# A change to a kernel

A Trainium2 kernel in Tile for eight cores. Each change is traced through the code before it is run; then its result is given, and at the end why.

## The inputs

From the reference program:

~~~python
kernel_name = 'mk_adj_resnorm_d2_adj_r2_647bff'
_drawn_inputs = setup_float32
def setup_float32(seed: int=0):
    np.random.seed(seed)
    _w = jnp.asarray
    def _rec_inputs():
        import jax
        import jax.numpy as jnp
        _gk = jax.random.key(0)
        x = -0.0002928 + 1 * jax.random.normal(jax.random.fold_in(_gk, 1), (2048, 512), jnp.float32)
        _w = (1.0 + jnp.arange(2048, dtype=jnp.float32)) ** (-0.5)
        _w = _w / _w.mean()
        _pij = jnp.clip(0.0078125 * _w[:, None] * _w[None, :], 0.0, 1.0)
        _a = jax.random.uniform(jax.random.fold_in(_gk, 2), (2048, 2048)) < _pij
        _af = _a.astype(jnp.float32)
        adj = _af
        return (x, adj)
    x, adj = _rec_inputs()
    def _L0_gnn_setup():
        import jax, jax.numpy as jnp
        import numpy as np
        N = 2048
        D_IN = 512
        H = 16
        DH = D_IN // H
        ALPHA = 0.2
        MASK_VAL = -65500.0
        key = jax.random.key(0)
        ks = jax.random.split(key, 7)
        x = jax.random.normal(ks[0], (N, D_IN), dtype=jnp.float32)
        adj = jax.random.randint(ks[1], (N, N), 0, 2).astype(jnp.float32)
        s = 1.0 / np.sqrt(D_IN)
        W_seq = jax.random.normal(ks[2], (D_IN, D_IN), dtype=jnp.float32) * s
        a1 = jax.random.normal(ks[3], (DH,), dtype=jnp.float32) / np.sqrt(DH)
        a2 = jax.random.normal(ks[4], (DH,), dtype=jnp.float32) / np.sqrt(DH)
        W_out = jax.random.normal(ks[5], (D_IN, D_IN), dtype=jnp.float32) * s
        b_out = jax.random.normal(ks[6], (D_IN,), dtype=jnp.float32) * 0.01
        return {'x': x, 'adj': adj, 'W_seq': W_seq, 'a1': a1, 'a2': a2, 'W_out': W_out, 'b_out': b_out}
    _L0_gnn_all = _L0_gnn_setup()
    _L0_gnn_in = {k: v for k, v in _L0_gnn_all.items() if k in ('W_seq', 'a1', 'a2', 'W_out', 'b_out')}
    del _L0_gnn_all
    def _L1_gnn_setup():
        import jax, jax.numpy as jnp
        import numpy as np
        N = 4096
        D = 512
        def adjacent_mat(adj):
            adj = adj + jnp.eye(adj.shape[0], dtype=adj.dtype)
            deg = jnp.sum(adj, axis=1)
            dinv = jnp.where(deg > 0, deg ** (-0.5), 0.0).astype(adj.dtype)
            return dinv[:, None] * adj * dinv[None, :]
        key = jax.random.key(0)
        k1, k2 = jax.random.split(key)
        x = jax.random.normal(k1, (N, D), dtype=jnp.float32)
        Coefficient2 = 1e-08 * jnp.ones((N, N), dtype=jnp.float32)
        A = jax.random.uniform(k2, (N, N), dtype=jnp.float32)
        return {'x': x, 'Coefficient2': Coefficient2, 'A': A}
    _L1_gnn_all = _L1_gnn_setup()
    _L1_gnn_in = {k: v for k, v in _L1_gnn_all.items() if k in ()}
    del _L1_gnn_all
    return {'x': x, 'adj': adj, 'L0_gnn_W_seq': _L0_gnn_in['W_seq'], 'L0_gnn_a1': _L0_gnn_in['a1'], 'L0_gnn_a2': _L0_gnn_in['a2'], 'L0_gnn_W_out': _L0_gnn_in['W_out'], 'L0_gnn_b_out': _L0_gnn_in['b_out']}
def setup_float32(seed=0):
    import zlib
    import numpy as np
    out = dict(_drawn_inputs(seed))
    spreads = {}
    factors = {}
    for name, (base, spread) in spreads.items():
        noise = np.random.default_rng([zlib.crc32(name.encode()), seed]).standard_normal(out[name].shape)
        drawn = base * np.exp(spread * noise) if base else spread * noise
        out[name] = jnp.asarray(drawn.astype(out[name].dtype))
    for name, factor in factors.items():
        out[name] = (out[name] * factor).astype(out[name].dtype)
    return out
def setup_inputs():
    return {k: jnp.asarray(v).astype(jnp.bfloat16) for k, v in setup_float32(0).items()}
~~~

## The kernel

This version passes the check below.

~~~python
from concourse import bass, mybir
from concourse.masks import make_identity
from concourse.replica_groups import get_cc_xor_peer_info
AF = mybir.ActivationFunctionType
OP = mybir.AluOpType
BF = mybir.dt.bfloat16
F32 = mybir.dt.float32
AX = mybir.AxisListType
GROUPS = [list(range(8))]
H = 16
NB = 8
NZ = 6
NX = H - NZ
LIM = 36.0
LSH = 46
OC, OG, OS = 0, NX, NX + NZ
OM = OS + 16
OW = OM + 2
OV = OW + 8
PA = OV + 16 * NZ
PB = 16 * NX
MASK = -65500.0
def input_shard_spec():
    rows = (("core_a", "core_b", "hbm"), None)
    return {"x": rows, "adj": rows}
def kernel(tc, ins, outs):
    nc = tc.nc
    with (
        tc.sbuf_pool(name="big", bufs=1) as big,
        tc.sbuf_pool(name="rot", bufs=3) as rot,
        tc.psum_pool(name="acc", bufs=1) as accp,
        tc.psum_pool(name="wrk", bufs=3) as wrk,
    ):
        ET = mybir.EngineType
        with tc.manual_schedule(engines={ET.PE, ET.Activation, ET.DVE, ET.Pool, ET.SP}):
            body(tc, nc, ins, outs[0], big, rot, accp, wrk)
def body(tc, nc, ins, out, big, rot, accp, wrk):
    x, adj = ins["x"], ins["adj"]
    W, a1, a2 = ins["L0_gnn_W_seq"], ins["L0_gnn_a1"], ins["L0_gnn_a2"]
    Wo, bo = ins["L0_gnn_W_out"], ins["L0_gnn_b_out"]
    V_, A_, P_, T_, G_ = nc.vector, nc.scalar, nc.gpsimd, nc.tensor, nc.sync
    def W1(shape, dt=F32):
        return wrk.tile(shape, dt, name="ps", tag="w")
    A_.preload_act_table_set("natural_log_exp_and_others")
    x_sb = big.tile([128, 2, 512], BF, name="x_sb")
    w_sb = big.tile([128, 4, 512], BF, name="w_sb", tag="w_sb")
    adjn = big.tile([128, 2, 2048], BF, name="adjn", tag="adjn")
    wo_sb = big.tile([128, 4, 512], BF, name="wo_sb")
    bo_sb = big.tile([1, 512], BF, name="bo_sb")
    arow = big.tile([1, 2, 32], BF, name="arow")
    for c, eng in enumerate((G_, A_)):
        eng.dma_start(out=w_sb[:, :, c * 256 : c * 256 + 256], in_=W.rearrange("(t p) f -> p t f", p=128)[:, :, c * 256 : c * 256 + 256])
    for b in range(2):
        G_.dma_start(out=x_sb[:, b, :], in_=x.rearrange("(b p) f -> p b f", p=128)[:, b, :])
    for b in range(2):
        G_.dma_start(out=adjn[:, b, :], in_=adj.rearrange("(b p) f -> p b f", p=128)[:, b, :])
    G_.dma_start(out=bo_sb[:], in_=bo[:].unsqueeze(0))
    G_.dma_start(out=wo_sb[:], in_=Wo.rearrange("(t p) f -> p t f", p=128))
    ones = big.tile([128, 512], BF, name="ones")
    V_.memset(ones[:], 1.0)
    ident = big.tile([128, 128], BF, name="ident")
    make_identity(nc, ident[:])
    P_.dma_start(out=arow[:, 0, :], in_=a1[:].unsqueeze(0))
    P_.dma_start(out=arow[:, 1, :], in_=a2[:].unsqueeze(0))
    bm = big.tile([128, 4, 16], F32, name="bm")
    V_.memset(bm[:], 0.0)
    for q in range(4):
        V_.memset(bm[32 * q : 32 * q + 32, :, :].rearrange("p t (u v) -> p t u v", u=4)[:, 0:1, 0, q : q + 1], 1.0)
        for t in range(1, 4):
            V_.memset(bm[32 * q : 32 * q + 32, t, 4 * t + q : 4 * t + q + 1], 1.0)
    epst = big.tile([128, 1], F32, name="epst")
    V_.memset(epst[:], 1e-5)
    onef = big.tile([128, 1], F32, name="onef")
    V_.memset(onef[:], 1.0 / 32.0)
    selx = big.tile([128, 2, 4, 32], mybir.dt.float32r, name="selx")
    V_.memset(selx[:].bitcast(F32), 0.0)
    V_.tensor_copy(selx[64:80].rearrange("p g q d -> p (g q) d")[:, 0:NZ, :], ident[64:80, 64 : 64 + NZ].unsqueeze(2).to_broadcast([16, NZ, 32]))
    misc = accp.tile([128, 512], F32, name="misc", tag="m")
    def warm(n, misc=misc):
        for _ in range(n):
            T_.matmul(misc[:], ones[:, 0:128], ones[:], start=True, stop=True, skip_group_check=True)
    warm(7)
    arep = big.tile([1, 2, 4, 32], BF, name="arep")
    WT = big.tile([128, 4, 512], BF, name="WT", tag="WT")
    xT = big.tile([128, 4, 256], BF, name="xT", tag="xT")
    def wtr(m, ps):
        for t in range(4):
            T_.transpose(ps[:, t, :], w_sb[:, t, m * 128 : m * 128 + 128], ident[:])
        dst = WT[:, m, :].rearrange("p (t f) -> p t f", t=4)
        if m % 2 == 0:
            V_.tensor_copy(dst, ps[:])
        else:
            A_.activation(dst, ps[:], AF.Copy)
    wtr(0, W1([128, 4, 128], BF))
    wtr(1, accp.tile([128, 4, 128], BF, name="wt1", tag="a0"))
    V_.tensor_copy(arep[:], arow[:].unsqueeze(2).to_broadcast([1, 2, 4, 32]))
    av_ps = accp.tile([128, 2], F32, name="av_ps", tag="a1")
    for s in range(2):
        T_.matmul(av_ps[:, s : s + 1], arep[:, s].rearrange("p q d -> p (q d)"), ones[0:1, 0:1], start=True, stop=True, skip_group_check=True)
    avf = big.tile([128, 2], F32, name="avf")
    V_.tensor_copy(avf[:], av_ps[:])
    ablk = big.tile([128, 4, 2, 16], BF, name="ablk")
    for s in range(2):
        V_.tensor_scalar(out=ablk[:, :, s, :], in0=bm[:], scalar1=avf[:, s : s + 1], scalar2=None, op0=OP.mult)
    wtr(2, W1([128, 4, 128], BF))
    wtr(3, accp.tile([128, 4, 128], BF, name="wt3", tag="m"))
    for b in range(2):
        ps = W1([128, 4, 128], BF)
        for t in range(4):
            T_.transpose(ps[:, t, :], x_sb[:, b, t * 128 : t * 128 + 128], ident[:])
        if b == 0:
            V_.tensor_copy(xT[:, :, 0:128], ps[:])
        else:
            A_.activation(xT[:, :, 128:256], ps[:], AF.Copy)
    wa_ps = W1([128, 4, 32])
    for t in range(4):
        for m in range(4):
            T_.matmul(wa_ps[:, t, :], WT[:, m, t * 128 : t * 128 + 128], ablk[:, m].rearrange("p s h -> p (s h)"), start=(m == 0), stop=(m == 3))
    Wa = big.tile([128, 4, 32], BF, name="Wa")
    V_.tensor_copy(Wa[:], wa_ps[:])
    seq_ps = [accp.tile([128, 512], F32, name=f"seq{b}", tag=f"a{2 + b}") for b in range(2)]
    def seq_mm(b, lo=0, hi=4):
        for t in range(lo, hi):
            T_.matmul(seq_ps[b][:], xT[:, t, b * 128 : b * 128 + 128], w_sb[:, t, :], start=(t == 0), stop=(t == 3))
    seq_mm(0, 0, 2)
    s_ps = accp.tile([128, 2, 2, 16], F32, name="s_ps", tag="a0")
    for b in range(2):
        for t in range(4):
            T_.matmul(s_ps[:, b].rearrange("p s h -> p (s h)"), xT[:, t, b * 128 : b * 128 + 128], Wa[:, t, :], start=(t == 0), stop=(t == 3))
    seq_mm(0, 2, 4)
    sT_ps = accp.tile([16, 256], F32, name="sT_ps", tag="a1")
    for t in range(4):
        T_.matmul(sT_ps[:], Wa[:, t, 0:16], xT[:, t, :], start=(t == 0), stop=(t == 3))
    seq_mm(1)
    pa32 = big.tile([128, 2, PA], F32, name="pa32")
    pb32 = big.tile([128, 2, PB], F32, name="pb32")
    V_.memset(pa32[:, :, OM + 1 : OM + 2], 0.0)
    pa = pa32[:].rearrange("p b f -> p (b f)").bitcast(BF).rearrange("p (b f) -> p b f", b=2)
    pb = pb32[:].rearrange("p b f -> p (b f)").bitcast(BF).rearrange("p (b f) -> p b f", b=2)
    sc = big.tile([128, 2, 2, 16], F32, name="sc")
    V_.tensor_scalar(out=sc[:], in0=s_ps[:], scalar1=-LIM, scalar2=LIM, op0=OP.max, op1=OP.min)
    w32 = big.tile([128, 2, 16], F32, name="w32")
    A_.activation(w32[:, :, 0:NZ], sc[:, :, 1, 0:NZ], AF.Exp, scale=0.2)
    cp = pa[:, :, 2 * OC : 2 * OC + 2 * NX].rearrange("p b (h t) -> p b h t", t=2)
    for b in range(2):
        A_.activation(cp[:, b], sc[:, b, 1, NZ:H].unsqueeze(2).to_broadcast([128, NX, 2]), AF.Exp, scale=-0.8)
    A_.activation(pa32[:, :, OG : OG + NZ], sc[:, :, 1, 0:NZ], AF.Exp, scale=0.8)
    A_.activation(pa[:, :, 2 * OW : 2 * OW + NZ], sc[:, :, 1, 0:NZ], AF.Exp, scale=0.2)
    A_.activation(pa[:, :, 2 * OW + NZ : 2 * OW + 16], sc[:, :, 1, NZ:H], AF.Exp)
    A_.activation(w32[:, :, NZ:H], sc[:, :, 1, NZ:H], AF.Exp)
    V_.tensor_copy(pa32[:, :, OS : OS + 16], s_ps[:, :, 1, :])
    V_.tensor_reduce(out=pa32[:, :, OM : OM + 1], in_=s_ps[:].rearrange("p b s h -> p b (s h)"), axis=AX.X, op=OP.max, apply_absolute_value=True)
    G1p = big.tile([128, 2, NZ, 2], BF, name="G1p")
    for b in range(2):
        A_.activation(G1p[:, b], sc[:, b, 0, 0:NZ].unsqueeze(2).to_broadcast([128, NZ, 2]), AF.Exp, scale=0.8)
    G1T = big.tile([16, 256], BF, name="G1T")
    scT = big.tile([16, 256], F32, name="scT")
    def values(b, lo, hi, dst):
        V_.tensor_tensor(
            out=dst.rearrange("p (h d) -> p h d", d=32), in0=seq_ps[b][:, lo * 32 : hi * 32].rearrange("p (h d) -> p h d", d=32),
            in1=w32[:, b, lo:hi].unsqueeze(2).to_broadcast([128, hi - lo, 32]), op=OP.mult)
    values(0, 0, NZ, pa[:, 0, 2 * OV : 2 * PA])
    values(0, NZ, H, pb[:, 0, :])
    V_.tensor_scalar(out=scT[:], in0=sT_ps[:], scalar1=-LIM, scalar2=LIM, op0=OP.max, op1=OP.min)
    adjm = big.tile([128, 2, 2048], BF, name="adjm", tag="adjm")
    rsum = big.tile([128, 2], F32, name="rsum")
    V_.tensor_scalar(out=adjm[:, 0, :], in0=adjn[:, 0, :], scalar1=1.0, scalar2=0.0, op0=OP.mult, op1=OP.add, accum_out=rsum[:, 0:1])
    A_.activation(adjm[:, 1, :], adjn[:, 1, :], AF.Copy, accum_out=rsum[:, 1:2])
    values(1, 0, NZ, pa[:, 1, 2 * OV : 2 * PA])
    values(1, NZ, H, pb[:, 1, :])
    A_.activation(G1T[:], scT[:], AF.Exp, scale=0.8)
    s1raw = big.tile([128, 2, 16], F32, name="s1raw")
    A_.activation(s1raw[:], s_ps[:, :, 0, :], AF.Copy)
    diag = big.tile([128, 2, NZ, 128], BF, name="diag")
    def diags(ib):
        P_.tensor_tensor(
            out=diag[:, ib].rearrange("p h (n t) -> p h n t", t=2),
            in0=ident[:].rearrange("p (n t) -> p n t", t=2).unsqueeze(1).to_broadcast([128, NZ, 64, 2]),
            in1=G1p[:, ib].unsqueeze(2).to_broadcast([128, NZ, 64, 2]), op=OP.mult,
        )
    Ua32 = [big.tile([128, NB, PA], F32, name=f"Ua{b}") for b in range(2)]
    Ub32 = [big.tile([128, NB, PB], F32, name=f"Ub{b}") for b in range(2)]
    Ua, Ub = ([t[:].rearrange("p r f -> p (r f)").bitcast(BF).rearrange("p (r f) -> p r f", r=NB) for t in u] for u in (Ua32, Ub32))
    symT = big.tile([128, NB, 2, 256], BF, name="symT")
    with tc.collective(replica_groups=GROUPS, shared_outs=[t[:] for t in (*Ua32, *Ub32, symT)], sems=5) as cc:
        for b in range(2):
            for k, (dst, src) in enumerate(((Ua32[b], pa32), (Ub32[b], pb32))):
                sem = cc.sems[2 * b + k]
                inc = cc.remote_dma_broadcast_einops(dst[:], src[:, b, :], remote_sem=sem, repeat="R p f -> S p R f")
                cc.wait_inc(sem, inc, acquire=[dst[:]])
            diags(b)
        inc = cc.remote_dma_broadcast_einops(symT[:], adjn[:], remote_sem=cc.sems[4], rearrange="R p b (S c) -> S p R b c")
        cc.wait_inc(cc.sems[4], inc, acquire=[symT[:]])
    adjT = big.tile([128, NB, 2, 256], BF, name="adjT")
    maskT = big.tile([128, NB, 2, 256], BF, name="maskT", tag="maskT")
    G1b = big.tile([128, NX, 256], BF, name="G1b", tag="G1b")
    zr = big.tile([128, 2], F32, name="zr")
    for b in range(2):
        V_.tensor_scalar(out=zr[:, b : b + 1], in0=rsum[:, b : b + 1], scalar1=0.0, scalar2=None, op0=OP.is_equal)
        V_.tensor_scalar(out=adjm[:, b, :], in0=adjn[:, b, :], scalar1=zr[:, b : b + 1], scalar2=None, op0=OP.add)
    def g1rows(k):
        ps = accp.tile([128, 2, 256], F32, name="gps", tag=f"a{(0, 1, 0, 2, 2)[k]}")
        for m in range(2):
            h = NZ + 2 * k + m
            T_.matmul(ps[:, m, :], ident[0:16, h : h + 1].to_broadcast([16, 128]), G1T[:], start=True, stop=True)
        A_.activation(G1b[:, 2 * k : 2 * k + 2, :], ps[:], AF.Copy)
    wm = accp.tile([128, 512], F32, name="wm", tag="m")
    warm(5, wm)
    g1rows(0), g1rows(1)
    warm(2, wm)
    g1rows(2)
    trs = [accp.tile([128, 4, 256], BF, name="tr", tag=f"a{k}") for k in (2, 3)]
    def mask_tr(ib, ks):
        for k in ks:
            hb, rr = divmod(k, 2)
            for r in range(4):
                c0 = (rr * 4 + r) * 256 + hb * 128
                T_.transpose(trs[k][:, r, ib * 128 : ib * 128 + 128], adjm[:, ib, c0 : c0 + 128], ident[:])
    mask_tr(0, (0, 1))
    def mask_out(k):
        hb, rr = divmod(k, 2)
        dst = maskT[:, rr * 4 : rr * 4 + 4, hb, :]
        if k == 1:
            A_.activation(dst, trs[k][:], AF.Copy)
        else:
            V_.tensor_copy(dst, trs[k][:])
    misc = accp.tile([128, 512], F32, name="misc2", tag="m")
    dz = big.tile([128, 2, 128], BF, name="dz")
    nzb = big.tile([128, 256], BF, name="nzb")
    for ib in range(2):
        P_.tensor_tensor(out=dz[:, ib, :], in0=ident[:], in1=zr[:, ib : ib + 1].to_broadcast([128, 128]), op=OP.mult)
    fl = "p r b c -> p (r b) c"
    def plain_adj():
        T_.matmul(misc[:, 256:512], ones[:, 0:128], dz[:].rearrange("p b f -> p (b f)"), start=True, stop=True, skip_group_check=True)
    def plain_adj2():
        A_.activation(nzb[:], misc[:, 256:512], AF.Copy, scale=-1.0)
        P_.dma_start(out=adjT[:].rearrange(fl), in_=nzb[:].unsqueeze(1).to_broadcast([128, 16, 256]), accum_op=OP.add)
    def plain_adj3():
        P_.dma_start(out=symT[:].rearrange(fl), in_=adjT[:].rearrange(fl), accum_op=OP.add, max_dma_last_dim=4096)
    acc = []
    started = set()
    def num(h, hb, R, src, last=False):
        g, q = divmod(h, 4)
        first = (g, q) not in started
        started.add((g, q))
        val = Ua[hb][:, R, 2 * OV + h * 32 : 2 * OV + h * 32 + 32] if h < NZ else Ub[hb][:, R, (h - NZ) * 32 : (h - NZ) * 32 + 32]
        T_.matmul(acc[g][32 * q : 32 * q + 32, 0:256], val, src,
                  start=first, stop=last, skip_group_check=True, tile_position=None)
    def den(h, hb, R, src, last=False):
        g, q = divmod(h, 4)
        sd = Ua[hb][:, R, 2 * OW + h : 2 * OW + h + 1].to_broadcast([128, 32])
        T_.matmul(acc[g][32 * q : 32 * q + 32, 256:512], sd, src, start=False, stop=last, skip_group_check=True)
    def comp(c):
        hb, R = divmod(c, NB)
        m = maskT[:, R, hb, :]
        for h in range(4):
            num(h, hb, R, m)
        for h in range(4, NZ):
            num(h, hb, R, m)
        T_.matmul(misc[64:80, 0:256], Ua[hb][:, R, 2 * OW : 2 * OW + 16], m, start=(c == 0), stop=(c == 15), skip_group_check=True)
    zps, Rts = {}, {}
    def zmm(n):
        s, k = divmod(n, 3)
        if s > 15:
            return
        hb, R = divmod(s, NB)
        ps = W1([128, 2, 256])
        zps[n] = ps
        c0 = R * 256 + hb * 128
        for ib in range(2):
            for q in range(4):
                T_.matmul(ps[32 * q : 32 * q + 32, :, ib * 128 : ib * 128 + 128], adjm[:, ib, c0 + 32 * q : c0 + 32 * q + 32],
                          diag[:, ib, 2 * k : 2 * k + 2, :], start=True, stop=True, skip_group_check=True)
    def relu(n):
        s, k = divmod(n, 3)
        if s > 15:
            return
        hb, R = divmod(s, NB)
        if k == 0:
            Rts[s] = rot.tile([128, NZ, 256], BF, name="Rt", tag="Rt", bufs=3)
        ps = zps.pop(n)
        for m in range(2):
            h = 2 * k + m
            A_.activation(Rts[s][:, h, :], ps[:, m, :], AF.Relu, bias=-1.0, scale=Ua32[hb][:, R, OG + h : OG + h + 1])
    XT = {}
    def xspan(g, n):
        return (NZ, 2, 4 * n, 4) if g == 1 else (4 * g, 4, 2 * n, 2)
    def xmax(g, n):
        h0, nh, s0, ns = xspan(g, n)
        hb, r0 = divmod(s0, NB)
        T = rot.tile([128, nh, ns, 256], BF, name="T", tag="T", bufs=12)
        XT[g, n] = T
        c0 = 2 * OC + 2 * (h0 - NZ)
        cb = Ua[hb][:, r0 : r0 + ns, c0 : c0 + 2 * nh].rearrange("p r (h t) -> p h r t", t=2)
        V_.tensor_tensor(
            out=T[:].rearrange("p h r (n t) -> p h r n t", t=2),
            in0=G1b[:, h0 - NZ : h0 - NZ + nh, :].rearrange("p h (n t) -> p h n t", t=2).unsqueeze(2).to_broadcast([128, nh, ns, 128, 2]),
            in1=cb.unsqueeze(3).to_broadcast([128, nh, ns, 128, 2]), op=OP.max,
        )
    def xmul(g, n, eng):
        h0, nh, s0, ns = xspan(g, n)
        hb, r0 = divmod(s0, NB)
        mk = maskT[:, r0 : r0 + ns, hb, :]
        T = XT[g, n][:]
        eng.tensor_tensor(out=T, in0=T, in1=mk.unsqueeze(1).to_broadcast([128, nh, ns, 256]), op=OP.mult)
    def xsrc(h, s):
        g = h // 4
        n, r = divmod(s, 4 if g == 1 else 2)
        return XT[g, n][:, h - xspan(g, n)[0], r, :]
    def quads(g, s, last=False):
        hb, R = divmod(s, NB)
        srcs = [Rts[s][:, h, :] if h < NZ else xsrc(h, s) for h in range(4 * g, 4 * g + 4)]
        for q in range(4):
            num(4 * g + q, hb, R, srcs[q], last)
        for q in range(4):
            den(4 * g + q, hb, R, srcs[q], last)
    def xsteps(u):
        if u == 0:
            xmax(1, 0)
        xmax(3, u)
        if u == 0:
            xmul(1, 0, V_)
        if u % 2 and u < 6:
            xmul(1, u // 2 + 1, V_)
        if u < 7:
            xmax(2, u + 1), xmul(2, u + 1, P_)
        if u == 0:
            mask_out(2)
        xmul(3, u, V_)
        if u == 0:
            mask_out(3)
        if u % 2 == 0 and u < 6:
            xmax(1, u // 2 + 1)
    deg = big.tile([128, 2], F32, name="deg")
    gpos = big.tile([128, 2], F32, name="gpos")
    dinv = big.tile([128, 2], F32, name="dinv")
    dhalf = big.tile([128, 2], F32, name="dhalf")
    dd = big.tile([128, 2], F32, name="dd")
    dcs = big.tile([128, 256], mybir.dt.float32r, name="dcs")
    dps = big.tile([128, 256], F32, name="dps")
    def den_comp1():
        A_.activation(dcs[64:80, :], misc[64:80, 0:256], AF.Copy)
    def den_comp2():
        for g in range(2):
            T_.matmul(acc[g][:, 256:512], selx[64:80, g].rearrange("p q d -> p (q d)"), dcs[64:80, :], start=False, stop=False, skip_group_check=True)
    def degrees():
        for k in range(4):
            for q in range(4):
                n = 4 * k + q
                T_.matmul(misc[32 * q : 32 * q + 32, 256:512], ones[:, 0:32], symT[:, n // 2, n % 2, :], start=(k == 0), stop=(k == 3), skip_group_check=True)
    def degrees1():
        A_.activation(dps[:], misc[:, 256:512], AF.Copy)
    def degrees2():
        for ib in range(2):
            T_.matmul(misc[:, ib : ib + 1], dps[:, ib * 128 : ib * 128 + 128], onef[:], start=True, stop=True, skip_group_check=True)
    def degrees3():
        V_.tensor_scalar(out=deg[:], in0=misc[:, 0:2], scalar1=0.5, scalar2=1.0, op0=OP.mult, op1=OP.add)
        V_.tensor_scalar(out=gpos[:], in0=deg[:], scalar1=0.0, scalar2=None, op0=OP.is_gt)
        V_.tensor_scalar(out=deg[:], in0=deg[:], scalar1=1e-30, scalar2=None, op0=OP.max)
    def degrees4():
        A_.activation(dinv[:], deg[:], AF.Ln)
        A_.activation(dinv[:], dinv[:], AF.Exp, scale=-0.5)
        V_.tensor_tensor(out=dinv[:], in0=dinv[:], in1=gpos[:], op=OP.mult)
        V_.tensor_scalar(out=dhalf[:], in0=dinv[:], scalar1=0.5, scalar2=None, op0=OP.mult)
        V_.tensor_tensor(out=dd[:], in0=dinv[:], in1=dinv[:], op=OP.mult)
    zmm(0)
    mask_tr(1, (0, 1))
    relu(0)
    zmm(1), zmm(2)
    xmax(2, 0), mask_out(0), xmul(2, 0, P_)
    acc.extend(accp.tile([128, 512], F32, name=f"acc{g}", tag=f"a{g}") for g in range(2))
    plain_adj()
    relu(1)
    g1rows(3)
    comp(0), comp(1)
    zmm(3)
    relu(2)
    g1rows(4)
    comp(2), comp(3)
    mask_out(1)
    zmm(4), zmm(5)
    trs.extend(accp.tile([128, 4, 256], BF, name="tr", tag=f"a{k}") for k in (2, 3))
    mask_tr(0, (2, 3)), mask_tr(1, (2, 3))
    LAGA, LAGB = 2, 2
    fm = big.tile([128, 2], F32, name="fm")
    fg = big.tile([128, 2], BF, name="fg")
    fi = big.tile([1, 1], mybir.dt.int32, name="fi")
    def flag1():
        for b in range(2):
            V_.tensor_reduce(out=fm[:, b : b + 1], in_=Ua32[b][:, :, OM], axis=AX.X, op=OP.max)
        V_.tensor_scalar(out=fg[:], in0=fm[:], scalar1=LIM, scalar2=None, op0=OP.is_gt)
    def flag2():
        for b in range(2):
            T_.matmul(misc[0:1, 0:1], fg[:, b : b + 1], ones[:, 0:1], start=(b == 0), stop=(b == 1), skip_group_check=True)
    def flag3():
        V_.tensor_copy(fi[:], misc[0:1, 0:1])
    hidT = big.tile([128, 4, 256], BF, name="hidT")
    def normalise(g):
        rden = rot.tile([128, 256], F32, name="rden", tag="rden", bufs=2)
        A_.activation(rden[:], acc[g][:, 256:512], AF.Ln, scale=2.0**-LSH)
        A_.activation(rden[:], rden[:], AF.Exp, scale=-1.0)
        V_.scalar_tensor_tensor(out=hidT[:, g, :], in0=acc[g][:, 0:256], scalar=2.0**-LSH, in1=rden[:], op0=OP.mult, op1=OP.mult)
    def project(g):
        for ib in range(2):
            T_.matmul(ps_o[ib][:], hidT[:, g, ib * 128 : ib * 128 + 128], wo_sb[:, g, :], start=False, stop=(g == 3))
    for s in range(16):
        if s == 1:
            acc.extend(accp.tile([128, 512], F32, name=f"acc{g}", tag=f"a{g}") for g in (2, 3))
            G_.dma_start(out=adjT[:], in_=maskT[:])
        if s == 12:
            flag3()
        if s % 2 == 0:
            xsteps(s // 2)
        if s == 4:
            flag1()
        if s == 3:
            plain_adj2()
        if s == 5:
            plain_adj3()
        if s > 0:
            relu(3 * s + 2)
            zmm(3 * s + 5)
        if 2 <= s < 8:
            comp(2 * s)
            comp(2 * s + 1)
        if s == 9:
            den_comp1()
        if s == 10:
            den_comp2()
            flag2()
        if s == 11:
            degrees()
        if s == 13:
            degrees1()
        if s < 15:
            quads(0, s)
            quads(1, s)
        if s >= LAGA:
            quads(2, s - LAGA)
        if s >= LAGB:
            quads(3, s - LAGB)
        relu(3 * s + 3), relu(3 * s + 4)
        zmm(3 * s + 6), zmm(3 * s + 7)
    for s in range(16 - LAGA, 16):
        quads(2, s, s == 15)
    degrees2()
    quads(0, 15, True), quads(1, 15, True)
    for s in range(16 - LAGB, 16):
        quads(3, s, s == 15)
    flag = nc.values_load(fi[0:1, 0:1], min_val=0, max_val=256)
    with tc.If(flag > 0):
        exact_attention(tc, nc, big, rot, wrk, adjn, Ua32, (Ua, Ub), s1raw, ident, acc)
    ps_o = [W1([128, 512]) for _ in range(2)]
    for ib in range(2):
        T_.matmul(ps_o[ib][:], ones[0:1, 0:128], bo_sb[:], start=True, stop=False)
    normalise(2)
    degrees3()
    normalise(0), normalise(1)
    project(2), project(0), project(1)
    normalise(3)
    degrees4()
    project(3)
    t1s = [big.tile([128, 512], F32, name=f"t1_{ib}") for ib in range(2)]
    es = [big.tile([128, 512], F32, name=f"e_{ib}") for ib in range(2)]
    x1 = big.tile([128, 2, 512], F32, name="x1", tag="WT")
    v = big.tile([128, 4, 2, 128], BF, name="v", tag="xT")
    dv = big.tile([128, 2, 512], F32, name="dv", tag="G1b")
    st6 = big.tile([128, 2, 6], F32, name="st6")
    mv = big.tile([128, 2, 2], F32, name="mv")
    rstd = big.tile([128, 2], F32, name="rstd")
    rdi = big.tile([128, 2], F32, name="rdi")
    A_.activation(es[0][:], ps_o[0][:], AF.Relu, scale=-1.0)
    V_.scalar_tensor_tensor(out=t1s[1][:], in0=ps_o[1][:], scalar=0.0, in1=x_sb[:, 1, :], op0=OP.max, op1=OP.add)
    V_.scalar_tensor_tensor(out=t1s[0][:], in0=ps_o[0][:], scalar=0.0, in1=x_sb[:, 0, :], op0=OP.max, op1=OP.add)
    A_.activation(es[0][:], es[0][:], AF.Exp, scale=-1.0)
    A_.activation(es[1][:], ps_o[1][:], AF.Relu, scale=-1.0)
    A_.activation(es[1][:], es[1][:], AF.Exp, scale=-1.0)
    for ib in range(2):
        V_.scalar_tensor_tensor(out=t1s[ib][:], in0=es[ib][:], scalar=1.0, in1=t1s[ib][:], op0=OP.min, op1=OP.add, accum_out=mv[:, ib, 0:1])
        V_.tensor_scalar(out=mv[:, ib, 1:2], in0=mv[:, ib, 0:1], scalar1=-1.0 / 512.0, scalar2=None, op0=OP.mult)
        A_.activation(es[ib][:], t1s[ib][:], AF.Square, bias=mv[:, ib, 1:2], accum_out=st6[:, ib, 0:1])
    A_.activation(rstd[:], st6[:, :, 0], AF.Ln, bias=epst[:, 0:1], scale=1.0 / 512.0)
    A_.activation(rstd[:], rstd[:], AF.Exp, scale=-0.5)
    V_.tensor_tensor(out=rdi[:], in0=rstd[:], in1=dinv[:], op=OP.mult)
    for ib in range(2):
        V_.tensor_scalar(
            out=v[:, :, ib, :], in0=t1s[ib][:].rearrange("p (k c) -> p k c", k=4), scalar1=mv[:, ib, 1:2], scalar2=rdi[:, ib : ib + 1],
            op0=OP.add, op1=OP.mult,
        )
    for ib in range(2):
        V_.tensor_scalar(out=x1[:, ib, :], in0=t1s[ib][:], scalar1=mv[:, ib, 1:2], scalar2=rstd[:, ib : ib + 1], op0=OP.add, op1=OP.mult)
        A_.activation(dv[:, ib, :], x1[:, ib, :], AF.Copy, scale=dd[:, ib : ib + 1])
    Vt = [big.tile([128, 2, NB, 2, 128], BF, name=f"V{k}", tag=("maskT", "V1")[k]) for k in range(2)]
    Z = big.tile([128, 4, NB, 2, 128], BF, name="Z", tag="Z")
    z = big.tile([128, 4, 2, 128], BF, name="z")
    t2 = big.tile([128, 2, 512], F32, name="t2", tag="w_sb")
    st2 = big.tile([128, 2, 2, 6], F32, name="st2")
    o = big.tile([128, 2, 512], BF, name="o")
    O = [big.tile([128, NB, 512], BF, name=f"O{k}", tag=("adjn", "adjm")[k]) for k in range(2)]
    Vk = [Vt[k // 2][:, k % 2] for k in range(4)]
    with tc.collective(replica_groups=GROUPS, shared_outs=[t[:] for t in (*Vt, Z, *O)], sems=10) as cc:
        for k in range(4):
            inc = cc.remote_dma_broadcast_einops(Vk[k], v[:, k], remote_sem=cc.sems[k], repeat="R p b f -> S p R b f")
            cc.wait_inc(cc.sems[k], inc, acquire=[Vk[k]])
        warm(30, misc)
        zt = {}
        def colsum(k, src, mat, tag):
            ps = W1([128, 256])
            for n in range(16):
                R, hb = divmod(n, 2)
                T_.matmul(ps[:], src[:, R, hb, :], mat[:, R, hb, :], start=(n == 0), stop=(n == 15))
            sb = rot.tile([128, 256], BF, name="zt", tag="zt", bufs=3)
            A_.activation(sb[:], ps[:], AF.Copy)
            zt[tag, k] = sb
        def back(k, tag):
            ps = accp.tile([128, 2, 128], BF, name="tb", tag=f"a{k}")
            for ib in range(2):
                T_.transpose(ps[:, ib, :], zt[tag, k][:, ib * 128 : ib * 128 + 128], ident[:])
            return ps
        def zfin(k):
            ps = back(k, "z")
            for ib in range(2):
                V_.scalar_tensor_tensor(
                    out=z[:, k, ib, :], in0=ps[:, ib, :], scalar=dhalf[:, ib : ib + 1], in1=dv[:, ib, k * 128 : k * 128 + 128], op0=OP.mult, op1=OP.add)
            inc = cc.remote_dma_broadcast_einops(Z[:, k], z[:, k], remote_sem=cc.sems[4 + k], repeat="R p b f -> S p R b f")
            cc.wait_inc(cc.sems[4 + k], inc, acquire=[Z[:, k]])
        colsum(0, Vk[0], symT, "z")
        for k in range(1, 4):
            colsum(k, Vk[k], symT, "z")
            zfin(k - 1)
        zfin(3)
        mv2 = big.tile([128, 2, 2], F32, name="mv2")
        rs2 = big.tile([128, 2], F32, name="rs2")
        nm2 = big.tile([128, 2], F32, name="nm2")
        outv = out.rearrange("(r b p) f -> b p r f", b=2, p=128)
        def ln2(ib):
            V_.bn_aggr(mv2[:, ib, :], st2[:, ib])
            A_.activation(rs2[:, ib : ib + 1], mv2[:, ib, 1:2], AF.Ln, bias=epst[:, 0:1])
            A_.activation(rs2[:, ib : ib + 1], rs2[:, ib : ib + 1], AF.Exp, scale=-0.5)
            V_.scalar_tensor_tensor(out=nm2[:, ib : ib + 1], in0=mv2[:, ib, 0:1], scalar=-1.0, in1=rs2[:, ib : ib + 1], op0=OP.mult, op1=OP.mult)
            V_.tensor_scalar(out=o[:, ib, 0:288], in0=t2[:, ib, 0:288], scalar1=mv2[:, ib, 0:1], scalar2=rs2[:, ib : ib + 1], op0=OP.subtract, op1=OP.mult)
            A_.activation(o[:, ib, 288:512], t2[:, ib, 288:512], AF.Identity, scale=rs2[:, ib : ib + 1], bias=nm2[:, ib : ib + 1])
            A_.dma_start(out=outv[ib][:, 0, :], in_=o[:, ib, :])
        yps = [W1([128, 512]) for _ in range(2)]
        for half in range(2):
            cs = slice(half * 256, half * 256 + 256)
            for ib in range(2):
                for n in range(16):
                    R, hb = divmod(n, 2)
                    T_.matmul(yps[ib][:, cs], adjT[:, R, hb, ib * 128 : ib * 128 + 128], Z[:, 2 * half : 2 * half + 2, R, hb, :],
                              start=(n == 0), stop=(n == 15), skip_group_check=True)
                V_.tensor_tensor(out=t2[:, ib, cs], in0=yps[ib][:, cs], in1=x1[:, ib, cs], op=OP.add)
                V_.bn_stats(st2[:, ib, half, :], t2[:, ib, cs])
                if half == 1:
                    ln2(ib)
        for arm in tc.SwitchCoreId([mybir.EngineType.Pool, mybir.EngineType.SP]):
            rank = arm.logical % 8
            base = arm.logical - rank
            for ib in range(2):
                if rank == 0:
                    total = 0
                    for r in range(1, 8):
                        total += get_cc_xor_peer_info(base + r, r, node_id_4=arm.node_id_4).peer_dma_mask.bit_count()
                    cc.wait_inc(cc.sems[8 + ib], total, acquire=[O[ib][:]])
                    G_.dma_start(out=outv[ib][:, 1:8, :], in_=O[ib][:, 1:8, :])
                else:
                    p = get_cc_xor_peer_info(arm.logical, rank, node_id_4=arm.node_id_4)
                    cc.remote_dma(
                        O[ib][:, rank, :], o[:, ib, :], remote_sem=cc.sems[8 + ib],
                        pid=p.peer_pid, routing_id=p.peer_routing_id, dma_engine_mask=p.peer_dma_mask,
                    )
def exact_attention(tc, nc, big, rot, wrk, adjn, U32, U, s1raw, ident, acc):
    V_, A_, T_ = nc.vector, nc.scalar, nc.tensor
    identf = big.tile([128, 128], F32, name="identf")
    V_.tensor_copy(identf[:], ident[:])
    winv = big.tile([128, 2, NB, H], F32, name="winv")
    for hb in range(2):
        V_.tensor_scalar(out=winv[:, hb], in0=U32[hb][:, :, OS : OS + 16], scalar1=-LIM, scalar2=LIM, op0=OP.max, op1=OP.min)
    for lo, hi, k in ((0, NZ, -0.2), (NZ, H, -1.0)):
        A_.activation(winv[:, :, :, lo:hi], winv[:, :, :, lo:hi], AF.Exp, scale=k)
    sqa = [big.tile([128, NB, 512], BF, name=f"sqa{hb}", tag=("V1", "adjm")[hb]) for hb in range(2)]
    for hb in range(2):
        for u, lo, hi, o in ((U[0], 0, NZ, 2 * OV), (U[1], NZ, H, 0)):
            V_.tensor_tensor(
                out=sqa[hb][:, :, lo * 32 : hi * 32].rearrange("p r (h d) -> p r h d", d=32),
                in0=u[hb][:, :, o : o + (hi - lo) * 32].rearrange("p r (h d) -> p r h d", d=32),
                in1=winv[:, hb, :, lo:hi].unsqueeze(3).to_broadcast([128, NB, hi - lo, 32]), op=OP.mult)
    buf = big.tile([128, 2, 2048], F32, name="xbuf", tag="Z")
    s2T = big.tile([16, 2048], F32, name="s2T", tag="maskT")
    hidN = big.tile([128, 2, 512], BF, name="hidN")
    den = big.tile([128, 1], F32, name="xden")
    mx = big.tile([128, 1], F32, name="xmx")
    sc, t = buf[:, 0, :], buf[:, 1, :]
    for c in range(4):
        ps = wrk.tile([16, 512], F32, name="ps", tag="w")
        for m in range(4):
            R, hb = divmod(4 * c + m, 2)
            T_.matmul(ps[:, 128 * m : 128 * m + 128], U32[hb][:, R, OS : OS + 16], identf[:], start=True, stop=True)
        V_.tensor_copy(s2T[:, 512 * c : 512 * c + 512], ps[:])
    with tc.For_i(0, H, 1) as h:
        sq = rot.tile([128, 2, NB, 32], BF, name="sq", tag="sq", bufs=1)
        for hb in range(2):
            V_.tensor_copy(sq[:, hb], sqa[hb][:, :, bass.ds(h * 32, 32)])
        sel = rot.tile([16, 128], F32, name="sel", tag="sel", bufs=1)
        V_.tensor_copy(sel[:], identf[0:16, bass.ds(h, 1)].to_broadcast([16, 128]))
        with tc.For_i(0, 2, 1) as ib:
            p = rot.tile([128, 2048], BF, name="p", tag="T", bufs=12)
            s1c = rot.tile([128, 1], F32, name="s1c", tag="s1c", bufs=1)
            V_.tensor_copy(s1c[:], s1raw[:, bass.ds(ib, 1), bass.ds(h, 1)].rearrange("p b f -> p (b f)"))
            pT = rot.tile([128, 16, 128], BF, name="pT", tag="T", bufs=12)
            for c in range(4):
                ps = wrk.tile([128, 512], F32, name="ps", tag="w")
                T_.matmul(ps[:], sel[:], s2T[:, 512 * c : 512 * c + 512], start=True, stop=True)
                V_.tensor_scalar(out=sc[:, 512 * c : 512 * c + 512], in0=ps[:], scalar1=s1c[:], scalar2=None, op0=OP.add)
            V_.scalar_tensor_tensor(out=sc, in0=sc, scalar=0.2, in1=sc, op0=OP.mult, op1=OP.max)
            V_.tensor_scalar(out=t, in0=adjn[:, bass.ds(ib, 1), :].rearrange("p b f -> p (b f)"), scalar1=-1.0, scalar2=-MASK, op0=OP.add, op1=OP.mult)
            V_.tensor_tensor(out=sc, in0=sc, in1=t, op=OP.add)
            V_.tensor_reduce(out=mx[:], in_=sc, axis=AX.X, op=OP.max)
            V_.tensor_scalar(out=sc, in0=sc, scalar1=mx[:], scalar2=None, op0=OP.subtract)
            A_.activation(sc, sc, AF.Exp, accum_out=den[:])
            V_.reciprocal(den[:], den[:])
            V_.tensor_scalar(out=p[:], in0=sc, scalar1=den[:], scalar2=None, op0=OP.mult)
            for c in range(2):
                ps = wrk.tile([128, 8, 128], BF, name="ps", tag="w")
                for m in range(8):
                    n = 8 * c + m
                    T_.transpose(ps[:, m, :], p[:, 128 * n : 128 * n + 128], ident[:])
                V_.tensor_copy(pT[:, 8 * c : 8 * c + 8, :], ps[:])
            po = wrk.tile([128, 32], F32, name="ps", tag="w")
            for n in range(16):
                R, hb = divmod(n, 2)
                T_.matmul(po[:], pT[:, n, :], sq[:, hb, R, :], start=(n == 0), stop=(n == 15))
            V_.tensor_copy(hidN[:, bass.ds(ib, 1), bass.ds(h * 32, 32)].rearrange("p b f -> p (b f)"), po[:])
    for ib in range(2):
        ps = wrk.tile([128, 4, 128], BF, name="ps", tag="w")
        for g in range(4):
            T_.transpose(ps[:, g, :], hidN[:, ib, 128 * g : 128 * g + 128], ident[:])
        for g in range(4):
            V_.tensor_copy(acc[g][:, 128 * ib : 128 * ib + 128], ps[:, g, :])
    for g in range(4):
        V_.memset(acc[g][:, 256:512], 1.0)
~~~

## The check

Each version is built for the chip and then run in the instruction-level simulator with its race detector on. The run must end, and the outputs must be finite and agree with the reference within bounds. A version can fail by a data race, a semaphore race, a deadlock, NaN or inf, wrong values, a read of memory that it has not written, or a refusal by the build. The simulator fills memory that was never written with NaN and refuses most reads of bytes that still belong to an earlier tile. Tile gives a tile its slot at its first write; tiles of one tag take their slots in the order in which the code first writes them, while other ready work may be reordered; a deadlock over slots is found when the kernel is built.

## Change 1, to the kernel above

~~~diff
--- before.py
+++ after.py
@@ -191,8 +191,7 @@
             diags(b)
         inc = cc.remote_dma_broadcast_einops(symT[:], adjn[:], remote_sem=cc.sems[4], rearrange="R p b (S c) -> S p R b c")
         cc.wait_inc(cc.sems[4], inc, acquire=[symT[:]])
-    adjT = big.tile([128, NB, 2, 256], BF, name="adjT")
-    maskT = big.tile([128, NB, 2, 256], BF, name="maskT", tag="maskT")
+    maskT = big.tile([128, NB, 2, 256], BF, name="maskT")
     G1b = big.tile([128, NX, 256], BF, name="G1b", tag="G1b")
     zr = big.tile([128, 2], F32, name="zr")
     for b in range(2):
@@ -225,6 +224,8 @@
         else:
             V_.tensor_copy(dst, trs[k][:])
     misc = accp.tile([128, 512], F32, name="misc2", tag="m")
+    nzr = big.tile([128, 2], F32, name="nzr")
+    P_.tensor_scalar(out=nzr[:], in0=zr[:], scalar1=-1.0, scalar2=1.0, op0=OP.mult, op1=OP.add)
     dz = big.tile([128, 2, 128], BF, name="dz")
     nzb = big.tile([128, 256], BF, name="nzb")
     for ib in range(2):
@@ -234,9 +235,9 @@
         T_.matmul(misc[:, 256:512], ones[:, 0:128], dz[:].rearrange("p b f -> p (b f)"), start=True, stop=True, skip_group_check=True)
     def plain_adj2():
         A_.activation(nzb[:], misc[:, 256:512], AF.Copy, scale=-1.0)
-        P_.dma_start(out=adjT[:].rearrange(fl), in_=nzb[:].unsqueeze(1).to_broadcast([128, 16, 256]), accum_op=OP.add)
+        P_.dma_start(out=symT[:].rearrange(fl), in_=nzb[:].unsqueeze(1).to_broadcast([128, 16, 256]), accum_op=OP.add)
     def plain_adj3():
-        P_.dma_start(out=symT[:].rearrange(fl), in_=adjT[:].rearrange(fl), accum_op=OP.add, max_dma_last_dim=4096)
+        P_.dma_start(out=symT[:].rearrange(fl), in_=maskT[:].rearrange(fl), accum_op=OP.add, max_dma_last_dim=4096)
     acc = []
     started = set()
     def num(h, hb, R, src, last=False):
@@ -317,20 +318,20 @@
     def xsteps(u):
         if u == 0:
             xmax(1, 0)
-        xmax(3, u)
-        if u == 0:
-            xmul(1, 0, V_)
-        if u % 2 and u < 6:
-            xmul(1, u // 2 + 1, V_)
         if u < 7:
             xmax(2, u + 1), xmul(2, u + 1, P_)
         if u == 0:
+            xmul(1, 0, V_)
+        xmax(3, u)
+        if u == 0:
             mask_out(2)
+        if u % 2 and u < 6:
+            xmul(1, u // 2 + 1, V_)
+        if u % 2 == 0 and u < 6:
+            xmax(1, u // 2 + 1)
         xmul(3, u, V_)
         if u == 0:
             mask_out(3)
-        if u % 2 == 0 and u < 6:
-            xmax(1, u // 2 + 1)
     deg = big.tile([128, 2], F32, name="deg")
     gpos = big.tile([128, 2], F32, name="gpos")
     dinv = big.tile([128, 2], F32, name="dinv")
@@ -406,7 +407,6 @@
     for s in range(16):
         if s == 1:
             acc.extend(accp.tile([128, 512], F32, name=f"acc{g}", tag=f"a{g}") for g in (2, 3))
-            G_.dma_start(out=adjT[:], in_=maskT[:])
         if s == 12:
             flag3()
         if s % 2 == 0:
@@ -443,20 +443,26 @@
         zmm(3 * s + 6), zmm(3 * s + 7)
     for s in range(16 - LAGA, 16):
         quads(2, s, s == 15)
-    degrees2()
+    ps_o = [W1([128, 512]) for _ in range(2)]
+    def bias():
+        for ib in range(2):
+            T_.matmul(ps_o[ib][:], ones[0:1, 0:128], bo_sb[:], start=True, stop=False)
+    bias()
+    normalise(2)
     quads(0, 15, True), quads(1, 15, True)
+    normalise(0), normalise(1)
     for s in range(16 - LAGB, 16):
         quads(3, s, s == 15)
+    project(2), project(0), project(1)
+    degrees2()
+    degrees3()
     flag = nc.values_load(fi[0:1, 0:1], min_val=0, max_val=256)
     with tc.If(flag > 0):
-        exact_attention(tc, nc, big, rot, wrk, adjn, Ua32, (Ua, Ub), s1raw, ident, acc)
-    ps_o = [W1([128, 512]) for _ in range(2)]
-    for ib in range(2):
-        T_.matmul(ps_o[ib][:], ones[0:1, 0:128], bo_sb[:], start=True, stop=False)
-    normalise(2)
-    degrees3()
-    normalise(0), normalise(1)
-    project(2), project(0), project(1)
+        exact_attention(tc, nc, big, rot, accp, adjn, Ua32, (Ua, Ub), s1raw, ident, acc)
+        bias()
+        for g in range(3):
+            normalise(g)
+            project(g)
     normalise(3)
     degrees4()
     project(3)
@@ -490,7 +496,7 @@
     for ib in range(2):
         V_.tensor_scalar(out=x1[:, ib, :], in0=t1s[ib][:], scalar1=mv[:, ib, 1:2], scalar2=rstd[:, ib : ib + 1], op0=OP.add, op1=OP.mult)
         A_.activation(dv[:, ib, :], x1[:, ib, :], AF.Copy, scale=dd[:, ib : ib + 1])
-    Vt = [big.tile([128, 2, NB, 2, 128], BF, name=f"V{k}", tag=("maskT", "V1")[k]) for k in range(2)]
+    Vt = [big.tile([128, 2, NB, 2, 128], BF, name=f"V{k}", tag=f"V{k}") for k in range(2)]
     Z = big.tile([128, 4, NB, 2, 128], BF, name="Z", tag="Z")
     z = big.tile([128, 4, 2, 128], BF, name="z")
     t2 = big.tile([128, 2, 512], F32, name="t2", tag="w_sb")
@@ -502,7 +508,7 @@
         for k in range(4):
             inc = cc.remote_dma_broadcast_einops(Vk[k], v[:, k], remote_sem=cc.sems[k], repeat="R p b f -> S p R b f")
             cc.wait_inc(cc.sems[k], inc, acquire=[Vk[k]])
-        warm(30, misc)
+        warm(30, accp.tile([128, 512], F32, name="wm", tag="m"))
         zt = {}
         def colsum(k, src, mat, tag):
             ps = W1([128, 256])
@@ -547,9 +553,9 @@
             for ib in range(2):
                 for n in range(16):
                     R, hb = divmod(n, 2)
-                    T_.matmul(yps[ib][:, cs], adjT[:, R, hb, ib * 128 : ib * 128 + 128], Z[:, 2 * half : 2 * half + 2, R, hb, :],
+                    T_.matmul(yps[ib][:, cs], maskT[:, R, hb, ib * 128 : ib * 128 + 128], Z[:, 2 * half : 2 * half + 2, R, hb, :],
                               start=(n == 0), stop=(n == 15), skip_group_check=True)
-                V_.tensor_tensor(out=t2[:, ib, cs], in0=yps[ib][:, cs], in1=x1[:, ib, cs], op=OP.add)
+                V_.scalar_tensor_tensor(out=t2[:, ib, cs], in0=yps[ib][:, cs], scalar=nzr[:, ib : ib + 1], in1=x1[:, ib, cs], op0=OP.mult, op1=OP.add)
                 V_.bn_stats(st2[:, ib, half, :], t2[:, ib, cs])
                 if half == 1:
                     ln2(ib)
@@ -586,17 +592,18 @@
                 in0=u[hb][:, :, o : o + (hi - lo) * 32].rearrange("p r (h d) -> p r h d", d=32),
                 in1=winv[:, hb, :, lo:hi].unsqueeze(3).to_broadcast([128, NB, hi - lo, 32]), op=OP.mult)
     buf = big.tile([128, 2, 2048], F32, name="xbuf", tag="Z")
-    s2T = big.tile([16, 2048], F32, name="s2T", tag="maskT")
+    s2T = big.tile([16, 2048], F32, name="s2T", tag="V0")
     hidN = big.tile([128, 2, 512], BF, name="hidN")
     den = big.tile([128, 1], F32, name="xden")
     mx = big.tile([128, 1], F32, name="xmx")
     sc, t = buf[:, 0, :], buf[:, 1, :]
-    for c in range(4):
-        ps = wrk.tile([16, 512], F32, name="ps", tag="w")
-        for m in range(4):
-            R, hb = divmod(4 * c + m, 2)
-            T_.matmul(ps[:, 128 * m : 128 * m + 128], U32[hb][:, R, OS : OS + 16], identf[:], start=True, stop=True)
-        V_.tensor_copy(s2T[:, 512 * c : 512 * c + 512], ps[:])
+    with tc.For_i(0, NB, 1) as R:
+        s2c = rot.tile([128, 2, 16], F32, name="s2c", tag="s2c", bufs=1)
+        ps = wrk.tile([16, 256], F32, name="ps", tag="m")
+        for hb in range(2):
+            V_.tensor_copy(s2c[:, hb, :], U32[hb][:, bass.ds(R, 1), OS : OS + 16].rearrange("p r f -> p (r f)"))
+            T_.matmul(ps[:, 128 * hb : 128 * hb + 128], s2c[:, hb, :], identf[:], start=True, stop=True)
+        V_.tensor_copy(s2T[:, bass.ds(R * 256, 256)], ps[:])
     with tc.For_i(0, H, 1) as h:
         sq = rot.tile([128, 2, NB, 32], BF, name="sq", tag="sq", bufs=1)
         for hb in range(2):
@@ -609,7 +616,7 @@
             V_.tensor_copy(s1c[:], s1raw[:, bass.ds(ib, 1), bass.ds(h, 1)].rearrange("p b f -> p (b f)"))
             pT = rot.tile([128, 16, 128], BF, name="pT", tag="T", bufs=12)
             for c in range(4):
-                ps = wrk.tile([128, 512], F32, name="ps", tag="w")
+                ps = wrk.tile([128, 512], F32, name="ps", tag="m")
                 T_.matmul(ps[:], sel[:], s2T[:, 512 * c : 512 * c + 512], start=True, stop=True)
                 V_.tensor_scalar(out=sc[:, 512 * c : 512 * c + 512], in0=ps[:], scalar1=s1c[:], scalar2=None, op0=OP.add)
             V_.scalar_tensor_tensor(out=sc, in0=sc, scalar=0.2, in1=sc, op0=OP.mult, op1=OP.max)
@@ -621,18 +628,18 @@
             V_.reciprocal(den[:], den[:])
             V_.tensor_scalar(out=p[:], in0=sc, scalar1=den[:], scalar2=None, op0=OP.mult)
             for c in range(2):
-                ps = wrk.tile([128, 8, 128], BF, name="ps", tag="w")
+                ps = wrk.tile([128, 8, 128], BF, name="ps", tag="m")
                 for m in range(8):
                     n = 8 * c + m
                     T_.transpose(ps[:, m, :], p[:, 128 * n : 128 * n + 128], ident[:])
                 V_.tensor_copy(pT[:, 8 * c : 8 * c + 8, :], ps[:])
-            po = wrk.tile([128, 32], F32, name="ps", tag="w")
+            po = wrk.tile([128, 32], F32, name="ps", tag="m")
             for n in range(16):
                 R, hb = divmod(n, 2)
                 T_.matmul(po[:], pT[:, n, :], sq[:, hb, R, :], start=(n == 0), stop=(n == 15))
             V_.tensor_copy(hidN[:, bass.ds(ib, 1), bass.ds(h * 32, 32)].rearrange("p b f -> p (b f)"), po[:])
     for ib in range(2):
-        ps = wrk.tile([128, 4, 128], BF, name="ps", tag="w")
+        ps = wrk.tile([128, 4, 128], BF, name="ps", tag="m")
         for g in range(4):
             T_.transpose(ps[:, g, :], hidN[:, ib, 128 * g : 128 * g + 128], ident[:])
         for g in range(4):
~~~

### Trace

1. Hunks in order.
 - `adjT` goes; `maskT` loses its shared tag.
 - `nzr` [128,2] F32 is added, written by Pool.
 - `plain_adj2` accumulates into `symT`; `plain_adj3` accumulates `maskT` into `symT`.
 - `xsteps` is reordered on DVE.
 - The `G_` copy into `adjT` goes.
 - The tail: `ps_o`, `bias()`, `normalise` and `project` for 2, 0, 1, `degrees2`, `degrees3` come before `tc.If`; the branch repeats bias, normalise and project; `exact_attention` gets `accp`.
 - `Vt[0]` takes tag `V0`; the 30 warm matmuls get a new tile of tag `m`.
 - The final product uses `maskT` and `nzr`.
 - `exact_attention`: `s2T` on `V0`, a `For_i` over R with `s2c`, PSUM tag `m`.

2. Names. Does any line still need `adjT`? Its users were the G_ copy, `plain_adj2`, `plain_adj3` and the yps matmul; all four are altered. `nzr` is written by `P_.tensor_scalar(out=nzr[:], in0=zr[:], scalar1=-1.0, scalar2=1.0, ...)`, after both DVE writes of `zr`. Operands are SBUF, so Pool may read them. `nzr` has no other writer.

3. Is `maskT` a valid stand-in for the transposed adjacency? `adjm[:, b, :] = adjn + zr`, with zr = 1 only where the row sum is 0. A normal row i gives its exact adjacency column. A zero row gives all ones, so yps there is a finite sum of Z, multiplied by nzr = 1 - 1 = 0. yps[ib] partition p is local row ib*128+p, and `zr[:, b]` comes from `rsum[:, b]` on partition p of block b: the same row. The result is 0 + x1, as before. The `scalar_tensor_tensor` has one PSUM tensor, one [P,1] SBUF scalar and one SBUF tensor; the Trainium skill's PSUM page allows a single PSUM tensor input on VectorE, and this respects it.

4. `symT` values. The collective delivers adj column slices (0 or 1). `nzb` = -zr per column c, then maskT[.., c] is added. For a normal row: a + 0 + m. For a zero row: a - 1 + 1 = a. All are small integers, exact in bf16. Column indices agree: dz flattened is (b f), as is c = ib*128+f in `mask_tr`.

5. Are the two accumulates ordered? Both are Pool DMAs into `symT`. The Trainium skill's DMA page warns that an accumulate loses another write in between and that one queue does not order them; a completion wait is required. Both name `symT[:].rearrange(fl)` as output, so the write-after-write dependency is visible to the tracker, which generates the semaphore waits. The first also follows `cc.wait_inc(cc.sems[4], inc, acquire=[symT[:]])`. The second reads maskT: mask_out(0) and (1) are before the loop, (2) and (3) in xsteps(0) at s=0, and the accumulate is at s=5. `degrees()` reads symT at s=11, colsum later.

6. Does Pool stall in a cycle? At s=3 it may wait for `symT` arrivals; each core issued its send earlier, inside the collective block, ahead of this. The ACT write of `nzb` waits for `plain_adj()` on PE, issued before the loop. There is no loop back.

7. xsteps by hand. u=0: xmax(1,0), xmax(2,1), Pool xmul(2,1), xmul(1,0), xmax(3,0), mask_out(2), xmax(1,1), xmul(3,0), mask_out(3). xmul(2,1) reads mask steps 2,3, in mask_out(0); xmul(1,0) steps 0..3, the same. u=1: xmul(1,1) reads steps 4..7, from mask_out(1), and its xmax ran at u=0. u=3 uses xmax(1,2) of u=2; u=5 uses xmax(1,3) of u=4. u=7: xmax(3,7), xmul(3,7). quads(1,4) runs at s=4, after u=1 and u=2; quads(1,12) at s=12, after xmul(1,3) at s=10.

8. T slots, 12 of them. Order of first writes: (2,0),(1,0),(2,1),(3,0),(1,1),(2,2),(3,1),(2,3),(3,2),(1,2),(2,4),(3,3), then (2,5) at s=8. (2,0) ends with quads(2,1) at s=3; (1,0) ends at s=3; (2,1) at s=5; (1,1) at s=7, ahead of (3,5) at s=10; (2,2) at s=7, ahead of (2,7) at s=12. Every release precedes its taker in PE order. mask_out(2) and (3) wait only on PE transposes issued before the loop, and acc[2], acc[3] are first written at s=2. No cycle forms.

9. Early `ps_o`. Tag `w` has 3 slots. The last zmm tiles are n=45..47, read by relu(45), relu(46) at s=14 and relu(47) at s=15, all ahead of `bias()`. ps_o takes two, leaving one until the ELU reads finish; nothing outside takes `w` meanwhile, and the branch now uses `m`. That closes the need for `accp` there.

10. normalise(2) follows quads(2,15,True); normalise(0) and (1) follow quads(0,15) and (1,15). quads(3,14) and (3,15) need xmul(3,7), issued on DVE before these. rden has 2 slots; the third Ln waits for the first DVE product, which needs only earlier work. project(2), (0), (1) then (3): start=False on a bank opened by bias, stop at g==3. The sum is the same.

11. Tag `m`. degrees2 writes misc[:, 0:2]; flag3 read misc at s=12, den_comp1 at s=9, degrees1 at s=13. degrees3 reads before the If. No later line names misc, because the warm calls now take a fresh tile. Tiles of `m` inside the branch each end with a DVE read before the next is written. Sizes reach 2 KiB, one bank.

12. Inside the branch: bias() restarts ps_o with start=True while the outer group has not stopped. Would that spoil numbers? first_mm clears and overwrites, so the recomputed sum replaces the old one; project(3) afterwards adds in both paths. Could a group check refuse it? These matmuls lack `skip_group_check`; the Trainium skill does not say what that flag checks. This stays open. The branch runs only if a |score| exceeds 36; with scores of order one the flag is 0.

13. Rewritten s2T: column R*256 + hb*128, formerly 128*(2R+hb): equal. s2c is [128,16] per hb, the matmul against identf gives [16,128]. s2T needs 8 KiB, as does Vt[0]; V0 is then taken by the collective, in the same way as `V1` follows sqa, in trace order.

14. Space: adjT's 8 KiB becomes V0's 8 KiB; growth is nzr and s2c, about 136 bytes plus padding. The total of roughly 203,300 bytes against about 212,800 leaves more than 5 KiB.

15. Weighing. The arithmetic with maskT and nzr is the same, slot orders have no cycle, and each moved read has its writer. The one residual doubt is step 12, a group check on the second bias(). The riskiest access is the pair of accumulates into symT, closed by both naming `symT[:]` as their output. The forecast is a pass.

Verdict before the run: it passes the check (chance of passing: 80 in 100).

### Result

The version passed the check.

## Why change 1 passed

A near version deadlocked:

~~~text
concourse.bass_interp.DeadlockException: Deadlock detected!
Tile ps_1776 (needed by I-1743, BassTileLoopBlock from kernel.py::606) is waiting for a slot of tag 'w' of pool 'wrk' (bufs=3); only 2 of that tag's slots are held (by ps_1632, ps_1633), but this control-flow block can't start until as many are free as its body uses.
If the tiles on a line above must be live at the same time, raise bufs= for their tag or give some of them another tag.
Core 0, ins I-1835, InstMatmult from kernel.py::643 deadlocked waiting for instruction I-1833, InstTensorCopy from kernel.py::639 to complete in instruction I-1835
[cut]
~~~

From that version to this one (the hunks that bear on the fault; one other is left out):

~~~diff
--- before.py
+++ after.py
@@ -455,7 +455,9 @@
         quads(3, s, s == 15)
     project(2), project(0), project(1)
+    degrees2()
+    degrees3()
     flag = nc.values_load(fi[0:1, 0:1], min_val=0, max_val=256)
     with tc.If(flag > 0):
-        exact_attention(tc, nc, big, rot, wrk, adjn, Ua32, (Ua, Ub), s1raw, ident, acc)
+        exact_attention(tc, nc, big, rot, accp, adjn, Ua32, (Ua, Ub), s1raw, ident, acc)
         bias()
         for g in range(3):
@@ -463,6 +465,4 @@
             project(g)
     normalise(3)
-    degrees2()
-    degrees3()
     degrees4()
     project(3)
@@ -509,5 +509,5 @@
             inc = cc.remote_dma_broadcast_einops(Vk[k], v[:, k], remote_sem=cc.sems[k], repeat="R p b f -> S p R b f")
             cc.wait_inc(cc.sems[k], inc, acquire=[Vk[k]])
-        warm(30, misc)
+        warm(30, accp.tile([128, 512], F32, name="wm", tag="m"))
         zt = {}
         def colsum(k, src, mat, tag):
@@ -598,10 +598,11 @@
     mx = big.tile([128, 1], F32, name="xmx")
     sc, t = buf[:, 0, :], buf[:, 1, :]
-    for c in range(4):
-        ps = wrk.tile([16, 512], F32, name="ps", tag="w")
-        for m in range(4):
-            R, hb = divmod(4 * c + m, 2)
-            T_.matmul(ps[:, 128 * m : 128 * m + 128], U32[hb][:, R, OS : OS + 16], identf[:], start=True, stop=True)
-        V_.tensor_copy(s2T[:, 512 * c : 512 * c + 512], ps[:])
+    with tc.For_i(0, NB, 1) as R:
+        s2c = rot.tile([128, 2, 16], F32, name="s2c", tag="s2c", bufs=1)
+        ps = wrk.tile([16, 256], F32, name="ps", tag="m")
+        for hb in range(2):
+            V_.tensor_copy(s2c[:, hb, :], U32[hb][:, bass.ds(R, 1), OS : OS + 16].rearrange("p r f -> p (r f)"))
+            T_.matmul(ps[:, 128 * hb : 128 * hb + 128], s2c[:, hb, :], identf[:], start=True, stop=True)
+        V_.tensor_copy(s2T[:, bass.ds(R * 256, 256)], ps[:])
     with tc.For_i(0, H, 1) as h:
         sq = rot.tile([128, 2, NB, 32], BF, name="sq", tag="sq", bufs=1)
@@ -616,5 +617,5 @@
             pT = rot.tile([128, 16, 128], BF, name="pT", tag="T", bufs=12)
             for c in range(4):
-                ps = wrk.tile([128, 512], F32, name="ps", tag="w")
+                ps = wrk.tile([128, 512], F32, name="ps", tag="m")
                 T_.matmul(ps[:], sel[:], s2T[:, 512 * c : 512 * c + 512], start=True, stop=True)
                 V_.tensor_scalar(out=sc[:, 512 * c : 512 * c + 512], in0=ps[:], scalar1=s1c[:], scalar2=None, op0=OP.add)
@@ -628,10 +629,10 @@
             V_.tensor_scalar(out=p[:], in0=sc, scalar1=den[:], scalar2=None, op0=OP.mult)
             for c in range(2):
-                ps = wrk.tile([128, 8, 128], BF, name="ps", tag="w")
+                ps = wrk.tile([128, 8, 128], BF, name="ps", tag="m")
                 for m in range(8):
                     n = 8 * c + m
                     T_.transpose(ps[:, m, :], p[:, 128 * n : 128 * n + 128], ident[:])
                 V_.tensor_copy(pT[:, 8 * c : 8 * c + 8, :], ps[:])
-            po = wrk.tile([128, 32], F32, name="ps", tag="w")
+            po = wrk.tile([128, 32], F32, name="ps", tag="m")
             for n in range(16):
                 R, hb = divmod(n, 2)
@@ -639,5 +640,5 @@
             V_.tensor_copy(hidN[:, bass.ds(ib, 1), bass.ds(h * 32, 32)].rearrange("p b f -> p (b f)"), po[:])
     for ib in range(2):
-        ps = wrk.tile([128, 4, 128], BF, name="ps", tag="w")
+        ps = wrk.tile([128, 4, 128], BF, name="ps", tag="m")
         for g in range(4):
             T_.transpose(ps[:, g, :], hidN[:, ib, 128 * g : 128 * g + 128], ident[:])
~~~

The weakest place is the hoisted `ps_o = [W1([128, 512]) for _ in range(2)]`. `bias()` writes both tiles before `tc.If`, and they stay live until the ELU reads, so the branch runs with two of the three slots of tag `w` held.

The near version had the same hoist but passed `wrk` to `exact_attention`, whose tiles used `tag="w"`. Its message says `only 2 of that tag's slots are held (by ps_1632, ps_1633)`, which are the two `ps_o` tiles, the only `w` tiles live across the branch, and that the block `can't start until as many are free as its body uses`. One slot was free and the holders are read only after the branch. The block is the `For_i` over h: counted from the hunk header `@@ -598,10`, line 606 of the near version is `with tc.For_i(0, H, 1) as h:`. The deciding rule comes from that message. The build found the deadlock, so no program existed.

This version passes `accp` and uses `tag="m"`, which has one slot (`bufs=1`). That slot must be free at the branch: `degrees2()` and `degrees3()` now precede the `If`, and `warm(30, accp.tile(...))` takes a fresh tile, so `misc` has its last use before the branch. Leaving `misc` live across it would likely block the loops in the same way (not run). In the kernel before the change, `ps_o` was created after the branch, so `w` was free there.

On a chip. No chip run of this version is shown, and a pass in the simulator leaves that open.

The trace in hindsight. Steps 9 and 11 decided it: 9 has two `w` slots held and "the branch now uses `m`", 11 shows `misc` has no later use. Neither states the message's rule, that the block `can't start until as many are free as its body uses`.

Recounted: the twelve T tiles before (2,5) and their releases in step 8, the 8,192 bytes of `s2T` and `Vt[0]` in step 13, and 8 + 128 = 136 bytes in step 14.

Step 14's "roughly 203,300 bytes" is printed without a sum, but the shapes of the tiles, one slot per tag times its `bufs`, add up to 203,324 bytes per partition before padding, so it holds; the build settles that the space suffices. Step 12's "scores of order one" is assumed. Its doubt about a group check on the second bias() is not settled by this run: the build accepted it, and that the branch ran is not shown. That the branch's values were exercised is not shown.

To carry over. When PSUM tiles are moved to stay live across a conditional that contains `For_i` loops, count the free slots of every tag the loop bodies use at block entry, and check that any tile holding the only slot of a tag that the branch's own tiles take, as `misc` held `m`, has its last use before it.
